# A change to a kernel

A Trainium2 kernel in raw Bass. Each change is traced through the code before it is run; then its result is given, and at the end why.

## The kernel

This version passes the check below.

~~~python
import concourse.bass as bass
from concourse import mybir
from contextlib import ExitStack
TABLES = 39
def build_tower(nc, dense_t, ids, tables, w1_fwd, w1_rev, b1, w2_t, b2, w_top1, b_top1, w_top2,
                b_top2, w_top3, y_out):
    F32, F32R, I32 = mybir.dt.float32, mybir.dt.float32r, mybir.dt.int32
    ALU = mybir.AluOpType
    ACT = mybir.ActivationFunctionType
    AX = mybir.AxisListType.X
    P = 128
    BATCH, FIELDS = ids.shape
    D = tables[0].shape[1]
    S = b1.shape[0]
    BLOCKS = BATCH // P
    TILES = 4
    STEPS_PER_BLOCK = D // TILES
    STEPS = BLOCKS * STEPS_PER_BLOCK
    LEAD = 2
    SHIFTS = (FIELDS + 1) // 2
    PAIRS = FIELDS * SHIFTS
    KS = P // FIELDS
    KR = KS * FIELDS
    KT = -(-SHIFTS // KS)
    k_rows = [min(KR, PAIRS - KR * t) for t in range(KT)]
    WIDE = FIELDS + SHIFTS - 1
    STEP_X0 = FIELDS * TILES
    NS = TILES * P
    PAIR = 2
    GM = 4
    KINDS = "AVAVAAVAAV"
    NG = len(KINDS)
    groups = [(g, min(GM, FIELDS - GM * g)) for g in range(NG)]
    V_GROUPS = [x for x in groups if KINDS[x[0]] == "V"]
    A_GROUPS = [x for x in groups if KINDS[x[0]] == "A"]
    NV, NA = len(V_GROUPS), len(A_GROUPS)
    V_OPS = sum(n for _, n in V_GROUPS)
    ADDS = NA - 2
    V_RING, A_RING = 2, 4
    assert (TILES * NV) % V_RING == 0 and (TILES * NA) % A_RING == 0
    assert KINDS[-1] == "V" and GM * NG >= FIELDS and all(n == GM for _, n in A_GROUPS)
    T_AT = 20
    STAGE_AT = T_AT - 3
    X0T_AT = T_AT + 2
    L1_AT = [11, 14, 18, 21, 25, 28, 32]
    PAIRS_AT = [at - 3 for at in L1_AT]
    RELU_AT = L1_AT[-1] + 1
    LO_AT = RELU_AT + 2
    P1_AT = 3
    FINISH_AT = [(2, 1), (2, 2), (2, 3), (3, 0), (3, 1)]
    HID1, HID2 = w_top1.shape[1], w_top2.shape[1]
    C1, C2 = HID1 // P, HID2 // P
    DENSE = dense_t.shape[0]
    ctx = ExitStack()
    with ctx:
        def sb(name, shape, dt=F32):
            return ctx.enter_context(nc.sbuf_tensor(name, shape, dt))
        def pb(name, shape):
            return ctx.enter_context(nc.psum_tensor(name, shape, F32))
        def sem(name):
            return ctx.enter_context(nc.semaphore(name))
        ids_sb = sb("ids_sb", [P, BLOCKS * FIELDS], I32)
        ids_blk = sb("ids_blk", [P, FIELDS], I32)
        rows = sb("rows", [P, FIELDS * D])
        x0 = sb("x0", [P, STEPS * STEP_X0])
        x0_step = sb("x0_step", [P, STEP_X0])
        x0_t = sb("x0_t", [PAIR * FIELDS, TILES // PAIR, P])
        scratch = nc.dram_tensor("x0_scratch", (WIDE, NS), F32, kind="Internal").ap()
        near = sb("near", [KR, NS])
        far = sb("far", [KR, KT, NS])
        pairs = sb("pairs", [KR, KT, NS])
        ident = sb("ident", [P, P])
        ones = sb("ones", [P, P])
        w1f = sb("w1f", [KR, KT, S])
        w1r = sb("w1r", [KR, KT, S])
        w1s = sb("w1s", [KR, KT, S])
        w2 = sb("w2", [S, FIELDS * S])
        w2_hi = sb("w2_hi", [S, FIELDS * S], F32R)
        w2_lo = sb("w2_lo", [S, FIELDS * S], F32R)
        b1c = sb("b1c", [S, 1])
        b2r = sb("b2r", [P, S])
        x1 = sb("x1", [S, NS])
        x1_hi = sb("x1_hi", [S, NS], F32R)
        x1_lo = sb("x1_lo", [S, NS], F32R)
        prod = sb("prod", [P, NA, GM * S])
        psum_g = sb("psum_g", [P, 2, GM * S])
        acc = sb("acc", [P, 2, 2 * S])
        fold = sb("fold", [P, GM * S])
        total = sb("total", [P, S])
        p1 = sb("p1", [S, STEPS * P])
        p2 = sb("p2", [P, STEPS * S])
        p1_t = sb("p1_t", [S, BATCH])
        p2_n = sb("p2_n", [P, BLOCKS, S])
        p2_t = sb("p2_t", [S, BATCH])
        dense = sb("dense", [DENSE, BATCH])
        wt1 = sb("wt1", [P, 2, HID1])
        wt1_dense = sb("wt1_dense", [DENSE, HID1])
        wt2 = sb("wt2", [P, C1, HID2])
        wt3 = sb("wt3", [P, C2])
        bt1 = sb("bt1", [P, C1])
        bt2 = sb("bt2", [P, C2])
        hid1 = sb("hid1", [P, C1, BATCH])
        hid2 = sb("hid2", [P, C2, BATCH])
        y_sb = sb("y_sb", [1, BATCH])
        yv = [pb(f"yv{i}", [P, GM * S]) for i in range(V_RING)]
        ya = [pb(f"ya{i}", [P, GM * S]) for i in range(A_RING)]
        x0_ps = pb("x0_ps", [PAIR * FIELDS, TILES // PAIR * P])
        x1_ps = pb("x1_ps", [P, NS])
        ids_in = sem("ids_in")
        w1_in = sem("w1_in")
        w2_in = sem("w2_in")
        bias_in = sem("bias_in")
        mlp_in = sem("mlp_in")
        ones_set = sem("ones_set")
        ident_set = sem("ident_set")
        ids_staged = sem("ids_staged")
        rows_in = sem("rows_in")
        x0_ready = sem("x0_ready")
        w1_fold = sem("w1_fold")
        w2_hi_set = sem("w2_hi_set")
        w2_lo_set = sem("w2_lo_set")
        x0_staged = sem("x0_staged")
        x0t_full = sem("x0t_full")
        x0t_set = sem("x0t_set")
        scratch_in = sem("scratch_in")
        factors_in = sem("factors_in")
        pairs_done = sem("pairs_done")
        l1_done = sem("l1_done")
        x1_done = sem("x1_done")
        hi_done = sem("hi_done")
        lo_done = sem("lo_done")
        p1_done = sem("p1_done")
        ya_full = sem("ya_full")
        yv_full = sem("yv_full")
        prod_done = sem("prod_done")
        added = sem("added")
        macs = sem("macs")
        fold_a = sem("fold_a")
        fold_b = sem("fold_b")
        fold_c = sem("fold_c")
        fold_d = sem("fold_d")
        p2_done = sem("p2_done")
        p_sums = sem("p_sums")
        p2t_full = sem("p2t_full")
        p2t_set = sem("p2t_set")
        h1_full = sem("h1_full")
        h1_set = sem("h1_set")
        h2_full = sem("h2_full")
        h2_set = sem("h2_set")
        y_full = sem("y_full")
        y_set = sem("y_set")
        y_stored = sem("y_stored")
        def x0_scalar(i, q, m):
            return x0[:, bass.ds(i * STEP_X0 + (m * TILES + q), 1)]
        def w2_cols(w, g, n):
            return w[:, GM * g * S:(GM * g + n) * S]
        block = ctx.enter_context(nc.Block())
        @block.sync
        def _(sp):
            sp.dma_start(ids_sb[:].rearrange("p (k f) -> p k f", f=FIELDS),
                         ids.rearrange("(k p) f -> p k f", p=P)).then_inc(ids_in, 16)
            full = KR * (KT - 1)
            for dst, src in ((w1f, w1_fwd), (w1r, w1_rev)):
                sp.dma_start(dst[:, 0:KT - 1, :],
                             src[0:full, :].rearrange("(t p) s -> p t s", p=KR)).then_inc(w1_in, 16)
                sp.dma_start(dst[0:k_rows[-1], KT - 1, :], src[full:PAIRS, :]).then_inc(w1_in, 16)
            sp.dma_start(b1c[:], b1.rearrange("(s a) -> s a", a=1)).then_inc(bias_in, 16)
            sp.dma_start(b2r[:], b2.partition_broadcast(P)).then_inc(bias_in, 16)
            sp.dma_start(w2[:], w2_t).then_inc(w2_in, 16)
            sp.dma_start(dense[:], dense_t).then_inc(mlp_in, 16)
            sp.dma_start(wt1[:], w_top1[0:2 * P, :].rearrange("(k p) n -> p k n", p=P)).then_inc(mlp_in, 16)
            sp.dma_start(wt1_dense[:], w_top1[2 * P:2 * P + DENSE, :]).then_inc(mlp_in, 16)
            sp.dma_start(wt2[:], w_top2.rearrange("(k p) n -> p k n", p=P)).then_inc(mlp_in, 16)
            sp.dma_start(wt3[:], w_top3).then_inc(mlp_in, 16)
            sp.dma_start(bt1[:], b_top1).then_inc(mlp_in, 16)
            sp.dma_start(bt2[:], b_top2).then_inc(mlp_in, 16)
            def spread_factors(i):
                sp.wait_ge(x0t_set, i + 1)
                for r in range(PAIR):
                    to = scratch.rearrange("f (j r b) -> f j r b", r=PAIR, b=P)[:, :, r, :]
                    of = x0_t[r * FIELDS:(r + 1) * FIELDS]
                    sp.dma_start(to[0:FIELDS], of).then_inc(scratch_in, 16)
                    sp.dma_start(to[FIELDS:WIDE], of[0:WIDE - FIELDS]).then_inc(scratch_in, 16)
                sp.wait_ge(scratch_in, (i + 1) * (32 * PAIR))
                if not (isinstance(i, int) and i == 0):
                    sp.wait_ge(l1_done, i)
                for j in range(KS):
                    part = slice(j * FIELDS, (j + 1) * FIELDS)
                    n = len(range(j, SHIFTS, KS))
                    src = bass.AP(scratch.tensor, j * NS, [[NS, FIELDS], [KS * NS, n], [1, NS]])
                    sp.dma_start(near[part, :], scratch[0:FIELDS, :]).then_inc(factors_in, 16)
                    sp.dma_start(far[part, 0:n, :], src).then_inc(factors_in, 16)
            spread_factors(0)
            with nc.sync.Fori(1, STEPS) as i:
                spread_factors(i)
            sp.wait_ge(y_set, 1)
            sp.dma_start(y_out.rearrange("b a -> a b"), y_sb[:]).then_inc(y_stored, 16)
            sp.wait_ge(y_stored, 16)
        @block.gpsimd
        def _(pool):
            def stage_ids(blk):
                nc.gpsimd.tensor_copy(ids_blk[:], ids_sb[:, bass.ds(blk * FIELDS, FIELDS)]).then_inc(ids_staged, 1)
                pool.wait_ge(ids_staged, blk + 1)
            def gather(fields):
                for f in fields:
                    nc.gpsimd.indirect_dma_start(
                        out=rows[:, f * D:(f + 1) * D], out_offset=None, in_=tables[f],
                        in_offset=bass.IndirectOffsetOnAxis(ap=ids_blk[:, f:f + 1], axis=0)).then_inc(rows_in, 16)
            def spread_x0(blk):
                pool.wait_ge(rows_in, (blk + 1) * (16 * FIELDS))
                n = STEPS_PER_BLOCK * STEP_X0
                nc.gpsimd.tensor_copy(
                    x0[:, bass.ds(blk * n, n)].rearrange("p (k f t) -> p k f t", k=STEPS_PER_BLOCK, t=TILES),
                    rows[:].rearrange("p (f k t) -> p k f t", k=STEPS_PER_BLOCK, t=TILES)
                ).then_inc(x0_ready, STEPS_PER_BLOCK)
            def add_tile(i, q, fields=()):
                tile = i * TILES + q
                out = psum_g[:, q % 2, :]
                for j in range(ADDS):
                    pool.wait_ge(prod_done, tile * NA + (j + 2))
                    if j == 0:
                        if not (isinstance(i, int) and i == 0 and q < 2):
                            pool.wait_ge(fold_a, tile - 1)
                        before = prod[:, 0, :]
                    else:
                        pool.wait_ge(added, tile * ADDS + j)
                        before = out
                    nc.gpsimd.tensor_tensor(out, before, prod[:, j + 1, :], ALU.add).then_inc(added, 1)
                    gather(fields[j::ADDS])
            def steps_and_block(steps, blk, fields):
                tiles, n = len(steps) * TILES, len(fields)
                for k, i in enumerate(steps):
                    for q in range(TILES):
                        at = k * TILES + q
                        add_tile(i, q, fields[at * n // tiles:(at + 1) * n // tiles])
                spread_x0(blk)
            pool.wait_ge(ids_in, 16)
            stage_ids(0)
            gather(range(FIELDS))
            nc.gpsimd.memset(ones[:], 1.0).then_inc(ones_set, 1)
            pool.wait_ge(ones_set, 1)
            nc.gpsimd.affine_select(out=ident[:], in_=ones[:], compare_op=ALU.is_equal, fill=0.0, base=0,
                                    pattern=[[-1, P]], channel_multiplier=1).then_inc(ident_set, 1)
            spread_x0(0)
            pool.wait_ge(x0_ready, STEPS_PER_BLOCK)
            stage_ids(1)
            gather(range(FIELDS // 2))
            steps_and_block(range(STEPS_PER_BLOCK - LEAD), 1, range(FIELDS // 2, FIELDS))
            with nc.gpsimd.Fori(2, BLOCKS) as blk:
                pool.wait_ge(x0_ready, blk * STEPS_PER_BLOCK)
                stage_ids(blk)
                first = blk * STEPS_PER_BLOCK - (STEPS_PER_BLOCK + LEAD)
                steps_and_block([first + k for k in range(STEPS_PER_BLOCK)], blk, range(FIELDS))
            with nc.gpsimd.Fori(STEPS - STEPS_PER_BLOCK - LEAD, STEPS) as i:
                for q in range(TILES):
                    add_tile(i, q)
        @block.tensor
        def _(pe):
            def transpose_x0(i):
                pe.wait_ge(x0_staged, i + 1)
                if not (isinstance(i, int) and i == 0):
                    pe.wait_ge(x0t_set, i)
                n = PAIR * FIELDS
                for j in range(TILES // PAIR):
                    last = nc.tensor.transpose(x0_ps[0:n, j * P:(j + 1) * P], x0_step[:, j * n:(j + 1) * n], ident[:])
                last.then_inc(x0t_full, 1)
            def layer1(i, t):
                pe.wait_ge(pairs_done, i * KT + (t + 1))
                if t == 0 and not (isinstance(i, int) and i == 0):
                    pe.wait_ge(x1_done, i)
                n = k_rows[t]
                last = nc.tensor.matmul(x1_ps[:], w1s[0:n, t, :], pairs[0:n, t, :],
                                        start=(t == 0), stop=(t == KT - 1))
                if t == KT - 1:
                    last.then_inc(l1_done, 1)
            def layer2(i, q, g, n):
                tile = i * TILES + q
                static = isinstance(i, int)
                if KINDS[g] == "V":
                    k = V_GROUPS.index((g, n))
                    if not (static and tile * NV + k < V_RING):
                        back = k - V_RING
                        done = sum(m for _, m in V_GROUPS[:back % NV + 1]) + (back // NV) * V_OPS
                        pe.wait_ge(macs, tile * V_OPS + done)
                    bank, full = yv[(q * NV + k) % V_RING], yv_full
                else:
                    k = A_GROUPS.index((g, n))
                    if not (static and tile * NA + k < A_RING):
                        pe.wait_ge(prod_done, tile * NA + (k - A_RING + 1))
                    bank, full = ya[(q * NA + k) % A_RING], ya_full
                out = bank[:, 0:n * S]
                hi, lo = x1_hi[:, q * P:(q + 1) * P], x1_lo[:, q * P:(q + 1) * P]
                nc.tensor.matmul(out, hi, w2_cols(w2_hi, g, n), start=True, stop=False)
                nc.tensor.matmul(out, hi, w2_cols(w2_lo, g, n), start=False, stop=False)
                nc.tensor.matmul(out, lo, w2_cols(w2_hi, g, n), start=False, stop=True).then_inc(full, 1)
            def step(i, ahead):
                for q in range(TILES):
                    if q == 0:
                        pe.wait_ge(lo_done, i * 2 + 1)
                    if q == TILES - 1:
                        pe.wait_ge(lo_done, i * 2 + 2)
                    for g, n in groups:
                        layer2(i, q, g, n)
                        at = q * NG + g
                        if ahead > 1 and at == T_AT:
                            transpose_x0(i + 2)
                        if ahead > 0 and at in L1_AT:
                            layer1(i + 1, L1_AT.index(at))
            pe.wait_ge(ident_set, 1)
            transpose_x0(0)
            transpose_x0(1)
            pe.wait_ge(w1_fold, 2)
            for t in range(KT):
                layer1(0, t)
            pe.wait_ge(w2_hi_set, 1)
            pe.wait_ge(w2_lo_set, 1)
            step(0, 2)
            with nc.tensor.Fori(1, STEPS - 2) as i:
                step(i, 2)
            step(STEPS - 2, 1)
            step(STEPS - 1, 0)
            pe.wait_ge(mlp_in, 16 * 7)
            pe.wait_ge(p_sums, 2)
            for k in range(BLOCKS):
                last = nc.tensor.transpose(x1_ps[:, k * P:(k + 1) * P], p2_n[:, k, :], ident[:])
            last.then_inc(p2t_full, 1)
            for c in range(C1):
                cols = slice(c * P, (c + 1) * P)
                nc.tensor.matmul(ya[c][:], wt1[:, 0, cols], p1_t[:], start=True, stop=False)
                nc.tensor.matmul(ya[c][:], wt1_dense[:, cols], dense[:], start=False, stop=False)
                pe.wait_ge(p2t_set, 1)
                nc.tensor.matmul(ya[c][:], wt1[:, 1, cols], p2_t[:], start=False, stop=True).then_inc(h1_full, 1)
            for k in range(C1):
                pe.wait_ge(h1_set, k + 1)
                for c in range(C2):
                    last = nc.tensor.matmul(yv[c][:], wt2[:, k, c * P:(c + 1) * P], hid1[:, k, :],
                                            start=(k == 0), stop=(k == C1 - 1))
                    if k == C1 - 1:
                        last.then_inc(h2_full, 1)
            for k in range(C2):
                pe.wait_ge(h2_set, k + 1)
                last = nc.tensor.matmul(x1_ps[0:1, :], wt3[:, k:k + 1], hid2[:, k, :],
                                        start=(k == 0), stop=(k == C2 - 1))
            last.then_inc(y_full, 1)
        @block.scalar
        def _(act):
            def stage_x0(i):
                act.wait_ge(x0_ready, i + 1)
                if not (isinstance(i, int) and i == 0):
                    act.wait_ge(x0t_full, i)
                nc.scalar.copy(x0_step[:].rearrange("p (t f) -> p f t", t=TILES),
                               x0[:, bass.ds(i * STEP_X0, STEP_X0)].rearrange("p (f t) -> p f t", t=TILES)
                               ).then_inc(x0_staged, 1)
            def copy_x0t(i):
                act.wait_ge(x0t_full, i + 1)
                if not (isinstance(i, int) and i == 0):
                    act.wait_ge(scratch_in, i * (32 * PAIR))
                    act.wait_ge(factors_in, i * (32 * KS))
                nc.scalar.copy(x0_t[:].rearrange("p j b -> p (j b)"), x0_ps[:]).then_inc(x0t_set, 1)
            def relu_x1(i):
                act.wait_ge(l1_done, i + 1)
                if not (isinstance(i, int) and i == 0):
                    act.wait_ge(lo_done, i * 2)
                    act.wait_ge(p1_done, i)
                nc.scalar.activation(x1[:], x1_ps[:], ACT.Relu, bias=b1c[:, 0:1]).then_inc(x1_done, 1)
            def split_hi(i, part):
                cols = slice(0, NS - P) if part == 0 else slice(NS - P, NS)
                act.wait_ge(x1_done, i + 1)
                if not (isinstance(i, int) and i == 0):
                    act.wait_ge(yv_full, i * (TILES * NV) - (NV if part == 0 else 0))
                nc.scalar.copy(x1_hi[:, cols], x1[:, cols]).then_inc(hi_done, 1)
            def products(i, q, k):
                g, n = A_GROUPS[k]
                tile = i * TILES + q
                act.wait_ge(ya_full, tile * NA + (k + 1))
                if not (isinstance(i, int) and tile == 0):
                    if k <= ADDS:
                        act.wait_ge(added, (tile - 1) * ADDS + max(k, 1))
                    else:
                        act.wait_ge(fold_a, tile)
                bank = ya[(q * NA + k) % A_RING]
                for j in range(n):
                    last = nc.scalar.activation(prod[:, k, j * S:(j + 1) * S], bank[:, j * S:(j + 1) * S],
                                                ACT.Copy, scale=x0_scalar(i, q, GM * g + j))
                last.then_inc(prod_done, 1)
            def step(i, ahead):
                for q in range(TILES):
                    for g, n in groups:
                        if KINDS[g] == "A":
                            products(i, q, A_GROUPS.index((g, n)))
                        at = q * NG + g
                        if ahead > 1 and at == STAGE_AT:
                            stage_x0(i + 2)
                        if ahead > 1 and at == X0T_AT:
                            copy_x0t(i + 2)
                        if ahead > 0 and at == RELU_AT:
                            relu_x1(i + 1)
                            split_hi(i + 1, 0)
                if ahead > 0:
                    split_hi(i + 1, 1)
            stage_x0(0)
            copy_x0t(0)
            stage_x0(1)
            copy_x0t(1)
            act.wait_ge(w2_in, 16)
            nc.scalar.copy(w2_hi[:], w2[:]).then_inc(w2_hi_set, 1)
            act.wait_ge(bias_in, 32)
            relu_x1(0)
            split_hi(0, 0)
            split_hi(0, 1)
            step(0, 2)
            with nc.scalar.Fori(1, STEPS - 2) as i:
                step(i, 2)
            step(STEPS - 2, 1)
            step(STEPS - 1, 0)
            act.wait_ge(p2t_full, 1)
            nc.scalar.copy(p2_t[:], x1_ps[:]).then_inc(p2t_set, 1)
            act.wait_ge(mlp_in, 16 * 7)
            for c in range(C1):
                act.wait_ge(h1_full, c + 1)
                nc.scalar.activation(hid1[:, c, :], ya[c][:], ACT.Relu, bias=bt1[:, c:c + 1]).then_inc(h1_set, 1)
            for c in range(C2):
                act.wait_ge(h2_full, c + 1)
                nc.scalar.activation(hid2[:, c, :], yv[c][:], ACT.Relu, bias=bt2[:, c:c + 1]).then_inc(h2_set, 1)
            act.wait_ge(y_full, 1)
            nc.scalar.copy(y_sb[:], x1_ps[0:1, :]).then_inc(y_set, 1)
        @block.vector
        def _(dve):
            def multiply_pairs(i, t):
                if t == 0:
                    dve.wait_ge(factors_in, i * (32 * KS) + 32 * KS)
                    if not (isinstance(i, int) and i == 0):
                        dve.wait_ge(l1_done, i)
                n = k_rows[t]
                nc.vector.tensor_tensor(pairs[0:n, t, :], near[0:n, :], far[0:n, t, :],
                                        ALU.mult).then_inc(pairs_done, 1)
            def split_lo(i, part):
                cols = slice(0, NS - P) if part == 0 else slice(NS - P, NS)
                dve.wait_ge(hi_done, i * 2 + (part + 1))
                nc.vector.tensor_tensor(x1_lo[:, cols], x1[:, cols], x1_hi[:, cols], ALU.subtract).then_inc(lo_done, 1)
            def sum_x1(i):
                dve.wait_ge(x1_done, i + 1)
                nc.vector.tensor_reduce(p1[:, bass.ds(i * P, P)], x1[:].rearrange("s (q b) -> s b q", b=P),
                                        AX, ALU.add).then_inc(p1_done, 1)
            def mac_group(i, q, k, first):
                g, n = V_GROUPS[k]
                tile = i * TILES + q
                dve.wait_ge(yv_full, tile * NV + (k + 1))
                bank = yv[(q * NV + k) % V_RING]
                for j in range(n):
                    op = sum(m for _, m in V_GROUPS[:k]) + j
                    half = acc[:, q % 2, (op % 2) * S:(op % 2 + 1) * S]
                    y = bank[:, j * S:(j + 1) * S]
                    x = x0_scalar(i, q, GM * g + j)
                    if op == 0:
                        nc.vector.scalar_tensor_tensor(out=half, in0=y, scalar=x, in1=b2r[:], op0=ALU.mult,
                                                       op1=ALU.add).then_inc(macs, 1)
                    elif op == 1:
                        nc.vector.tensor_scalar(half, y, x, None, ALU.mult).then_inc(macs, 1)
                    else:
                        dve.wait_ge(macs, tile * V_OPS + (op - 1))
                        nc.vector.scalar_tensor_tensor(out=half, in0=y, scalar=x, in1=half, op0=ALU.mult,
                                                       op1=ALU.add).then_inc(macs, 1)
                    if (k, j) in FINISH_AT and not (first and q == 0):
                        part = FINISH_AT.index((k, j))
                        if q > 0:
                            finish_tile(i, q - 1, part)
                        else:
                            finish_tile(i - 1, TILES - 1, part)
            def finish_tile(i, q, part):
                tile = i * TILES + q
                begun = isinstance(i, int) and tile == 0
                if part == 0:
                    dve.wait_ge(added, (tile + 1) * ADDS)
                    dve.wait_ge(prod_done, (tile + 1) * NA)
                    if not begun:
                        dve.wait_ge(fold_d, tile)
                    nc.vector.tensor_tensor(fold[:], psum_g[:, q % 2, :], prod[:, NA - 1, :], ALU.add).then_inc(fold_a, 1)
                if part == 1:
                    dve.wait_ge(fold_a, tile + 1)
                    nc.vector.tensor_tensor(fold[:, 0:2 * S], fold[:, 0:2 * S], fold[:, 2 * S:4 * S], ALU.add).then_inc(fold_b, 1)
                if part == 2:
                    dve.wait_ge(fold_b, tile + 1)
                    dve.wait_ge(macs, (tile + 1) * V_OPS)
                    nc.vector.tensor_tensor(fold[:, 0:2 * S], fold[:, 0:2 * S], acc[:, q % 2, :], ALU.add).then_inc(fold_c, 1)
                if part == 3:
                    dve.wait_ge(fold_c, tile + 1)
                    if not begun:
                        dve.wait_ge(p2_done, tile)
                    nc.vector.tensor_tensor(total[:], fold[:, 0:S], fold[:, S:2 * S], ALU.add).then_inc(fold_d, 1)
                if part == 4:
                    dve.wait_ge(fold_d, tile + 1)
                    out = p2[:, bass.ds(i * S, S)]
                    if q == 0:
                        nc.vector.tensor_scalar(out, total[:], 0.0, None, ALU.max).then_inc(p2_done, 1)
                    else:
                        dve.wait_ge(p2_done, tile)
                        nc.vector.scalar_tensor_tensor(out=out, in0=total[:], scalar=0.0, in1=out, op0=ALU.max,
                                                       op1=ALU.add).then_inc(p2_done, 1)
            def step(i, first, ahead):
                for q in range(TILES):
                    for g, n in groups:
                        if KINDS[g] == "V":
                            mac_group(i, q, V_GROUPS.index((g, n)), first)
                        at = q * NG + g
                        if at == P1_AT:
                            sum_x1(i)
                        if ahead > 0 and at in PAIRS_AT:
                            multiply_pairs(i + 1, PAIRS_AT.index(at))
                        if ahead > 0 and at == LO_AT:
                            split_lo(i + 1, 0)
                if ahead > 0:
                    split_lo(i + 1, 1)
            dve.wait_ge(w1_in, 16 * 4)
            nc.vector.tensor_tensor(w1s[:, 0:KT - 1, :], w1f[:, 0:KT - 1, :], w1r[:, 0:KT - 1, :],
                                    ALU.add).then_inc(w1_fold, 1)
            dve.wait_ge(w1_fold, 1)
            nc.vector.tensor_copy(w1s[0:FIELDS, 0, :], w1f[0:FIELDS, 0, :])
            nc.vector.tensor_tensor(w1s[0:k_rows[-1], KT - 1, :], w1f[0:k_rows[-1], KT - 1, :],
                                    w1r[0:k_rows[-1], KT - 1, :], ALU.add).then_inc(w1_fold, 1)
            dve.wait_ge(w2_hi_set, 1)
            nc.vector.tensor_tensor(w2_lo[:], w2[:], w2_hi[:], ALU.subtract).then_inc(w2_lo_set, 1)
            dve.wait_ge(bias_in, 32)
            for t in range(KT):
                multiply_pairs(0, t)
            split_lo(0, 0)
            split_lo(0, 1)
            step(0, True, 1)
            with nc.vector.Fori(1, STEPS - 1) as i:
                step(i, False, 1)
            step(STEPS - 1, False, 0)
            for part in range(len(FINISH_AT)):
                finish_tile(STEPS - 1, TILES - 1, part)
            dve.wait_ge(p1_done, STEPS)
            nc.vector.tensor_reduce(p1_t[:].rearrange("s (k b) -> s k b", b=P),
                                    p1[:].rearrange("s (k j b) -> s k b j", k=BLOCKS, b=P),
                                    AX, ALU.add).then_inc(p_sums, 1)
            dve.wait_ge(p2_done, STEPS * TILES)
            nc.vector.tensor_reduce(p2_n[:], p2[:].rearrange("p (k j s) -> p k s j", k=BLOCKS, s=S),
                                    AX, ALU.add).then_inc(p_sums, 1)
def kernel(**inputs):
    import numpy as np
    import concourse.bacc as bacc
    from concourse import mybir as mb
    from concourse.bass_utils import run_bass_kernel_spmd
    fields = TABLES
    shifts = (fields + 1) // 2
    m = np.tile(np.arange(fields), shifts)
    far = (m + np.repeat(np.arange(shifts), fields)) % fields
    w1 = np.asarray(inputs["L0_rec_W1"])
    def columns(a):
        return np.asarray(a).reshape(-1, 128).T
    arrays = {
        "dense_t": np.asarray(inputs["dense_ctx"]).T,
        "ids": inputs["ids"],
        **{f"tbl_{f}": inputs[f"tbl_{f}"] for f in range(fields)},
        "w1_fwd": w1[:, m, far].T,
        "w1_rev": w1[:, far, m].T,
        "b1": inputs["L0_rec_b1"],
        "w2_t": np.asarray(inputs["L0_rec_W2"]).transpose(1, 2, 0).reshape(128, -1),
        "b2": inputs["L0_rec_b2"],
        "w_top1": inputs["W_top1"], "b_top1": columns(inputs["b_top1"]),
        "w_top2": inputs["W_top2"], "b_top2": columns(inputs["b_top2"]),
        "w_top3": columns(inputs["W_top3"]),
    }
    arrays = {k: np.ascontiguousarray(a) for k, a in arrays.items()}
    batch = arrays["ids"].shape[0]
    nc = bacc.Bacc("TRN2", target_bir_lowering=False, num_devices=1)
    aps = {k: nc.dram_tensor(k, a.shape, mb.dt.from_np(a.dtype), kind="ExternalInput").ap() for k, a in arrays.items()}
    tables = [aps.pop(f"tbl_{f}") for f in range(fields)]
    y_out = nc.dram_tensor("y_out", (batch, 1), mb.dt.float32, kind="ExternalOutput").ap()
    build_tower(nc, tables=tables, y_out=y_out, **aps)
    result = run_bass_kernel_spmd(nc, [arrays], core_ids=[0])
    return result.results[0]["y_out"]
~~~

## The check

Each version is built for the chip and then run in the instruction-level simulator with its race detector on. The run must end, and the outputs must be finite and agree with the reference within bounds. A version can fail by a data race, a semaphore race, a deadlock, NaN or inf, wrong values, a read of memory that it has not written, or a refusal by the build. The simulator fills memory that was never written with NaN and refuses most reads of bytes that still belong to an earlier tile.

## Change 1, to the kernel above

~~~diff
--- before.py
+++ after.py
@@ -43,10 +43,11 @@
     STAGE_AT = T_AT - 3
     X0T_AT = T_AT + 2
     L1_AT = [11, 14, 18, 21, 25, 28, 32]
-    PAIRS_AT = [at - 3 for at in L1_AT]
+    PAIRS_AT = [at - 4 for at in L1_AT]
     RELU_AT = L1_AT[-1] + 1
     LO_AT = RELU_AT + 2
     P1_AT = 3
+    FAR0_BY = "VAVVAAA"
     FINISH_AT = [(2, 1), (2, 2), (2, 3), (3, 0), (3, 1)]
     HID1, HID2 = w_top1.shape[1], w_top2.shape[1]
     C1, C2 = HID1 // P, HID2 // P
@@ -61,8 +62,9 @@
             return ctx.enter_context(nc.semaphore(name))
         ids_sb = sb("ids_sb", [P, BLOCKS * FIELDS], I32)
         ids_blk = sb("ids_blk", [P, FIELDS], I32)
-        rows = sb("rows", [P, FIELDS * D])
+        rows = sb("rows", [P, WIDE * D])
         x0 = sb("x0", [P, STEPS * STEP_X0])
+        factors0 = sb("factors0", [P, KT + 1, TILES * KR])
         x0_step = sb("x0_step", [P, STEP_X0])
         x0_t = sb("x0_t", [PAIR * FIELDS, TILES // PAIR, P])
         scratch = nc.dram_tensor("x0_scratch", (WIDE, NS), F32, kind="Internal").ap()
@@ -106,6 +108,7 @@
         ya = [pb(f"ya{i}", [P, GM * S]) for i in range(A_RING)]
         x0_ps = pb("x0_ps", [PAIR * FIELDS, TILES // PAIR * P])
         x1_ps = pb("x1_ps", [P, NS])
+        far0_banks = yv + ya
         ids_in = sem("ids_in")
         w1_in = sem("w1_in")
         w2_in = sem("w2_in")
@@ -119,6 +122,13 @@
         w1_fold = sem("w1_fold")
         w2_hi_set = sem("w2_hi_set")
         w2_lo_set = sem("w2_lo_set")
+        wrap_set = sem("wrap_set")
+        near0_laid = sem("near0_laid")
+        far0_laid_a = sem("far0_laid_a")
+        far0_laid_v = sem("far0_laid_v")
+        near0_full = sem("near0_full")
+        near0_set = sem("near0_set")
+        far0_full = sem("far0_full")
         x0_staged = sem("x0_staged")
         x0t_full = sem("x0t_full")
         x0t_set = sem("x0t_set")
@@ -150,6 +160,11 @@
         y_full = sem("y_full")
         y_set = sem("y_set")
         y_stored = sem("y_stored")
+        def factor0_rows(shift, n):
+            return bass.AP(rows, (shift or 0) * D, [[WIDE * D, P], [1, TILES], [0 if shift is None else D, n],
+                                                    [D, FIELDS]])
+        def factor0_slot(slot, n):
+            return factors0[:, slot, :].rearrange("p (q j m) -> p q j m", q=TILES, j=KS)[:, :, 0:n, :]
         def x0_scalar(i, q, m):
             return x0[:, bass.ds(i * STEP_X0 + (m * TILES + q), 1)]
         def w2_cols(w, g, n):
@@ -175,22 +190,20 @@
             sp.dma_start(bt1[:], b_top1).then_inc(mlp_in, 16)
             sp.dma_start(bt2[:], b_top2).then_inc(mlp_in, 16)
             def spread_factors(i):
-                sp.wait_ge(x0t_set, i + 1)
+                sp.wait_ge(x0t_set, i)
                 for r in range(PAIR):
                     to = scratch.rearrange("f (j r b) -> f j r b", r=PAIR, b=P)[:, :, r, :]
                     of = x0_t[r * FIELDS:(r + 1) * FIELDS]
                     sp.dma_start(to[0:FIELDS], of).then_inc(scratch_in, 16)
                     sp.dma_start(to[FIELDS:WIDE], of[0:WIDE - FIELDS]).then_inc(scratch_in, 16)
-                sp.wait_ge(scratch_in, (i + 1) * (32 * PAIR))
-                if not (isinstance(i, int) and i == 0):
-                    sp.wait_ge(l1_done, i)
+                sp.wait_ge(scratch_in, i * (32 * PAIR))
+                sp.wait_ge(l1_done, i)
                 for j in range(KS):
                     part = slice(j * FIELDS, (j + 1) * FIELDS)
                     n = len(range(j, SHIFTS, KS))
                     src = bass.AP(scratch.tensor, j * NS, [[NS, FIELDS], [KS * NS, n], [1, NS]])
                     sp.dma_start(near[part, :], scratch[0:FIELDS, :]).then_inc(factors_in, 16)
                     sp.dma_start(far[part, 0:n, :], src).then_inc(factors_in, 16)
-            spread_factors(0)
             with nc.sync.Fori(1, STEPS) as i:
                 spread_factors(i)
             sp.wait_ge(y_set, 1)
@@ -211,7 +224,7 @@
                 n = STEPS_PER_BLOCK * STEP_X0
                 nc.gpsimd.tensor_copy(
                     x0[:, bass.ds(blk * n, n)].rearrange("p (k f t) -> p k f t", k=STEPS_PER_BLOCK, t=TILES),
-                    rows[:].rearrange("p (f k t) -> p k f t", k=STEPS_PER_BLOCK, t=TILES)
+                    rows[:, 0:FIELDS * D].rearrange("p (f k t) -> p k f t", k=STEPS_PER_BLOCK, t=TILES)
                 ).then_inc(x0_ready, STEPS_PER_BLOCK)
             def add_tile(i, q, fields=()):
                 tile = i * TILES + q
@@ -243,6 +256,10 @@
                                     pattern=[[-1, P]], channel_multiplier=1).then_inc(ident_set, 1)
             spread_x0(0)
             pool.wait_ge(x0_ready, STEPS_PER_BLOCK)
+            pool.wait_ge(x0_staged, 1)
+            pool.wait_ge(near0_laid, 1)
+            pool.wait_ge(far0_laid_a, FAR0_BY.count("A"))
+            pool.wait_ge(far0_laid_v, FAR0_BY.count("V"))
             stage_ids(1)
             gather(range(FIELDS // 2))
             steps_and_block(range(STEPS_PER_BLOCK - LEAD), 1, range(FIELDS // 2, FIELDS))
@@ -256,10 +273,15 @@
                     add_tile(i, q)
         @block.tensor
         def _(pe):
+            def transpose_factor0(bank, slot, n):
+                for q in range(TILES):
+                    last = nc.tensor.transpose(bank[0:n, q * P:(q + 1) * P],
+                                               factors0[:, slot, q * KR:q * KR + n], ident[:])
+                return last
             def transpose_x0(i):
-                pe.wait_ge(x0_staged, i + 1)
-                if not (isinstance(i, int) and i == 0):
-                    pe.wait_ge(x0t_set, i)
+                pe.wait_ge(x0_staged, i)
+                if not (isinstance(i, int) and i == 1):
+                    pe.wait_ge(x0t_set, i - 1)
                 n = PAIR * FIELDS
                 for j in range(TILES // PAIR):
                     last = nc.tensor.transpose(x0_ps[0:n, j * P:(j + 1) * P], x0_step[:, j * n:(j + 1) * n], ident[:])
@@ -307,10 +329,24 @@
                         if ahead > 0 and at in L1_AT:
                             layer1(i + 1, L1_AT.index(at))
             pe.wait_ge(ident_set, 1)
-            transpose_x0(0)
-            transpose_x0(1)
+            pe.wait_ge(near0_laid, 1)
+            transpose_factor0(x1_ps, KT, KR).then_inc(near0_full, 1)
             pe.wait_ge(w1_fold, 2)
             for t in range(KT):
+                if FAR0_BY[t] == "V":
+                    pe.wait_ge(far0_laid_v, FAR0_BY[:t + 1].count("V"))
+                else:
+                    pe.wait_ge(far0_laid_a, FAR0_BY[:t + 1].count("A"))
+                if t >= len(far0_banks):
+                    pe.wait_ge(pairs_done, t - len(far0_banks) + 1)
+                transpose_factor0(far0_banks[t % len(far0_banks)], t, k_rows[t]).then_inc(far0_full, 1)
+                if t == 2:
+                    transpose_x0(1)
+                if t == 3:
+                    pe.wait_ge(near0_set, 1)
+                if t >= 3:
+                    layer1(0, t - 3)
+            for t in range(KT - 3, KT):
                 layer1(0, t)
             pe.wait_ge(w2_hi_set, 1)
             pe.wait_ge(w2_lo_set, 1)
@@ -345,17 +381,19 @@
         @block.scalar
         def _(act):
             def stage_x0(i):
-                act.wait_ge(x0_ready, i + 1)
-                if not (isinstance(i, int) and i == 0):
-                    act.wait_ge(x0t_full, i)
-                nc.scalar.copy(x0_step[:].rearrange("p (t f) -> p f t", t=TILES),
-                               x0[:, bass.ds(i * STEP_X0, STEP_X0)].rearrange("p (f t) -> p f t", t=TILES)
-                               ).then_inc(x0_staged, 1)
+                if isinstance(i, int) and i == 1:
+                    act.wait_ge(rows_in, 16 * FIELDS)
+                    of = rows[:, 0:FIELDS * D].rearrange("p (f d) -> p f d", d=D)[:, :, TILES:2 * TILES]
+                else:
+                    act.wait_ge(x0_ready, i + 1)
+                    act.wait_ge(x0t_full, i - 1)
+                    of = x0[:, bass.ds(i * STEP_X0, STEP_X0)].rearrange("p (f t) -> p f t", t=TILES)
+                nc.scalar.copy(x0_step[:].rearrange("p (t f) -> p f t", t=TILES), of).then_inc(x0_staged, 1)
             def copy_x0t(i):
-                act.wait_ge(x0t_full, i + 1)
-                if not (isinstance(i, int) and i == 0):
-                    act.wait_ge(scratch_in, i * (32 * PAIR))
-                    act.wait_ge(factors_in, i * (32 * KS))
+                act.wait_ge(x0t_full, i)
+                if not (isinstance(i, int) and i == 1):
+                    act.wait_ge(scratch_in, (i - 1) * (32 * PAIR))
+                    act.wait_ge(factors_in, (i - 1) * (32 * KS))
                 nc.scalar.copy(x0_t[:].rearrange("p j b -> p (j b)"), x0_ps[:]).then_inc(x0t_set, 1)
             def relu_x1(i):
                 act.wait_ge(l1_done, i + 1)
@@ -398,12 +436,21 @@
                             split_hi(i + 1, 0)
                 if ahead > 0:
                     split_hi(i + 1, 1)
-            stage_x0(0)
-            copy_x0t(0)
-            stage_x0(1)
-            copy_x0t(1)
             act.wait_ge(w2_in, 16)
             nc.scalar.copy(w2_hi[:], w2[:]).then_inc(w2_hi_set, 1)
+            act.wait_ge(rows_in, 16 * FIELDS)
+            nc.scalar.copy(factor0_slot(KT, KS), factor0_rows(None, KS)).then_inc(near0_laid, 1)
+            act.wait_ge(wrap_set, 1)
+            for t in range(KT):
+                if FAR0_BY[t] == "A":
+                    n = k_rows[t] // FIELDS
+                    nc.scalar.copy(factor0_slot(t, n), factor0_rows(KS * t, n)).then_inc(far0_laid_a, 1)
+                if t == 1:
+                    act.wait_ge(near0_full, 1)
+                    nc.scalar.copy(near[:], x1_ps[0:KR, :]).then_inc(near0_set, 1)
+                    stage_x0(1)
+                if t == KT - 2:
+                    copy_x0t(1)
             act.wait_ge(bias_in, 32)
             relu_x1(0)
             split_hi(0, 0)
@@ -427,13 +474,18 @@
         @block.vector
         def _(dve):
             def multiply_pairs(i, t):
-                if t == 0:
-                    dve.wait_ge(factors_in, i * (32 * KS) + 32 * KS)
-                    if not (isinstance(i, int) and i == 0):
+                n = k_rows[t]
+                if isinstance(i, int) and i == 0:
+                    if t == 0:
+                        dve.wait_ge(near0_set, 1)
+                    dve.wait_ge(far0_full, t + 1)
+                    far_t = far0_banks[t % len(far0_banks)][0:n, :]
+                else:
+                    if t == 0:
+                        dve.wait_ge(factors_in, i * (32 * KS))
                         dve.wait_ge(l1_done, i)
-                n = k_rows[t]
-                nc.vector.tensor_tensor(pairs[0:n, t, :], near[0:n, :], far[0:n, t, :],
-                                        ALU.mult).then_inc(pairs_done, 1)
+                    far_t = far[0:n, t, :]
+                nc.vector.tensor_tensor(pairs[0:n, t, :], near[0:n, :], far_t, ALU.mult).then_inc(pairs_done, 1)
             def split_lo(i, part):
                 cols = slice(0, NS - P) if part == 0 else slice(NS - P, NS)
                 dve.wait_ge(hi_done, i * 2 + (part + 1))
@@ -521,6 +573,15 @@
             dve.wait_ge(w2_hi_set, 1)
             nc.vector.tensor_tensor(w2_lo[:], w2[:], w2_hi[:], ALU.subtract).then_inc(w2_lo_set, 1)
             dve.wait_ge(bias_in, 32)
+            dve.wait_ge(rows_in, 16 * (WIDE - FIELDS))
+            nc.vector.tensor_copy(rows[:, FIELDS * D:WIDE * D],
+                                  rows[:, 0:(WIDE - FIELDS) * D]).then_inc(wrap_set, 1)
+            dve.wait_ge(wrap_set, 1)
+            dve.wait_ge(rows_in, 16 * FIELDS)
+            for t in range(KT):
+                if FAR0_BY[t] == "V":
+                    n = k_rows[t] // FIELDS
+                    nc.vector.tensor_copy(factor0_slot(t, n), factor0_rows(KS * t, n)).then_inc(far0_laid_v, 1)
             for t in range(KT):
                 multiply_pairs(0, t)
             split_lo(0, 0)
~~~

### Trace

1. The diff, hunk by hunk.
 - `PAIRS_AT` moves from at-3 to at-4; `FAR0_BY = "VAVVAAA"` is new.
 - `rows` grows to WIDE*D columns. `factors0` [128, KT+1, TILES*KR] is new. `far0_banks = yv + ya`.
 - New semaphores: wrap_set, near0_laid, far0_laid_a, far0_laid_v, near0_full, near0_set, far0_full.
 - Helpers `factor0_rows` and `factor0_slot`.
 - SP: `spread_factors(0)` is removed and its waits are renumbered.
 - Pool: `spread_x0` reads a slice of `rows`; four waits precede `stage_ids(1)`.
 - PE: `transpose_factor0` fills x1_ps and the six banks; `transpose_x0(0)` is gone.
 - ACT: `stage_x0(0)` and `copy_x0t(0)` are gone, `stage_x0(1)` reads `rows`, and laying copies plus the `near` copy are added.
 - DVE: `multiply_pairs(0, t)` reads PSUM; the wrap copy and laying copies are added.

2. Constants. FIELDS=39, SHIFTS=20, PAIRS=780, KS=3, KR=117, KT=7, k_rows = six of 117 then 78, WIDE=58, NS=512. A groups are 0,2,4,5,7,8 (NA=6) and V groups are 1,3,6,9 (NV=4). Copying x1_ps [128,512] into p2_t sets BATCH=512, so BLOCKS=4. D is not printed.

3. Space. With D=16, HID1=512 and HID2=256 (the most that four `ya` and two `yv` banks serve), the tensors add up as follows. ids 780, rows 3712, x0 9984, factors0 14976, x0_step and x0_t 1648, near/far/pairs 30720, ident and ones 1024, w1 10752, w2 59904, biases 516, x1 trio 6144, prod 12288, psum_g 4096, acc/fold/total 4608, p1 and p2 16384, p1_t/p2_n/p2_t/dense 8192, wt1/wt1_dense/wt2 10240, small weights 32, hid1/hid2/y 14336. The sum is 210336 bytes, against about 208 KiB usable by the Trainium skill's SBUF page. It fits under those dimensions. For any other D the total changes. PSUM gains no tensor.

4. Are the factor patterns right? `factor0_rows(KS*t, n)` reads `rows[p, (3t+j+m)*D+q]`. The last slot has t=6, n=2, so its highest field is 18+1+38=57, inside 58. The partition step is one row, 58*D. The old code took `far` row j*39+m of tile t from scratch row m+j+3t, which is the same field. The slot for t=6 holds columns q*117 to q*117+77, which is what `q * KR:q * KR + n` transposes. Output column q*128+b equals scratch's (j r b) order. Fields 39 to 57 are written by the wrap copy. These patterns close.

5. Is the wrap copy ordered after its gathers? `dve.wait_ge(rows_in, 16 * (WIDE - FIELDS))` waits for 304 while Pool has issued 39 gathers on one semaphore, up to 624. The Trainium skill's DMA page warns that with several DMAs in flight on one semaphore, engine completions of a later one can fill the count before an earlier one has landed. Count 304 therefore does not prove that fields 0 to 18 landed. The following `dve.wait_ge(rows_in, 16 * FIELDS)` comes after the copy and does not help it. This is a possible fault; whether the detector separates increments of one queue is not shown.

6. Renumbered counters. `stage_x0(1)` makes x0_staged 1 and `transpose_x0(1)` waits for 1. `copy_x0t(1)` waits x0t_full 1 and SP trip 1 waits x0t_set 1. For i=2, staging waits x0t_full 1, the transpose waits x0t_set 1, and the copy waits scratch_in 64 and factors_in 96, exactly one trip's increments. At the last i all are the old values less one trip. SP's `l1_done >= i` guards `near` and `far`. `multiply_pairs(1, 0)` waits factors_in 96. All close.

7. Is there a start-up cycle? ACT lays near; PE waits near0_laid, transposes into x1_ps and raises near0_full. DVE wraps once w2_hi_set, bias and rows are in, then lays t=0,2,3. ACT lays t=1, copies near and stages x0(1), then lays t=4 and t=5. PE issues `transpose_x0(1)` after t=2, which meets `copy_x0t(1)` after ACT's t=5. At t=3 PE waits near0_set, then layer1(0,0) waits pairs_done 1, which DVE gives after far0_full 1. At t=6 PE reuses yv[0] after pairs_done 1. Totals at Pool are A=4 and V=3, as in the string. No cycle appears.

8. Banks. layer1(0,0) overwrites x1_ps after near0_set, so ACT's read is over. Layer 2's unguarded first uses of `yv` and `ya` follow layer1(0,6), which waits pairs_done 7, so every DVE read of those banks is done. Each multiply has one PSUM input, which is legal. Moving PAIRS_AT to 7,10,14,17,21,24,28 leaves every wait in place.

9. Overwriting `rows`. Pool's block 1 gathers wait for x0_staged 1, near0_laid 1 and all laying counts; the wrap read precedes the V layings through wrap_set. Closed.

10. Which waits left with the removed blocks? `stage_x0(0)` held `act.wait_ge(x0_ready, i + 1)`, and `stage_x0(1)` now waits `rows_in, 16 * FIELDS` instead. Who still needs x0_ready? `products` reads `scale=x0_scalar(i, q, GM * g + j)` and `mac_group` reads `x0_scalar` too; both read `x0`, written by Pool's `spread_x0(0)`, whose only signal is x0_ready.

11. ACT's route to products(0,0,0): w2_in, rows_in, wrap_set, near0_full, x0t_full, bias_in, l1_done, x1_done and ya_full 1. At tile 0 the `added` wait is skipped. The next x0_ready wait is `stage_x0(2)` at at=17, in tile q=1, after all six products of tile 0.

12. Is there an indirect route through PE or DVE? PE's waits on Pool come to ident_set alone, raised before `spread_x0(0)`. Its others come from ACT and DVE. DVE's early waits are w1_in, w1_fold, w2_hi_set, bias_in, rows_in, wrap_set, near0_set, far0_full, hi_done, yv_full, macs, x1_done, factors_in and l1_done. Its first wait on a Pool result after the spread is `added` in `finish_tile(0, 0, 0)`, called in q=1; mac_group(0,0,0) reads `x0` before that. rows_in is raised by the gathers and orders only `rows`.

13. In the old code the path was x0_ready, ACT staging, x0_staged, x0t_full, x0t_set, factors_in, pairs_done, so both readers were covered. The direct route bypasses it. Pool's write of `x0` block 0 and the tile 0 scalar reads by ACT and DVE have no ordering edge. Pool's own wait on x0_ready orders only Pool.

14. Weighing. The unordered `x0` accesses exist on every schedule and are a data race on SBUF, even if timing makes the values right. The partial rows_in count in step 5 ranks second; it would show as a semaphore race or as a race on `rows`. If Pool were late enough, `x0` could be read before it is written, but nothing makes that certain. The forecast is a data race on `x0`, between `spread_x0(0)` and the first layer 2 products or macs.

Verdict before the run: it fails with a data race (chance of passing: 5 in 100).

### Result

The version failed with a semaphore race.

~~~text
SemaphoreRace: DVE (I-3547) waits for semaphore $108 rows_in >= 304, which can be met by Pool (I-99) (incremented it to 16), Pool (I-102) (incremented it to 32), Pool (I-105) (incremented it to 48), Pool (I-108) (incremented it to 64), Pool (I-111) (incremented it to 80), Pool (I-114) (incremented it to 96), Pool (I-117) (incremented it to 112), Pool (I-120) (incremented it to 128), Pool (I-123) (incremented it to 144), Pool (I-126) (incremented it to 160), Pool (I-129) (incremented it to 176), Pool (I-132) (incremented it to 192), Pool (I-135) (incremented it to 208), Pool (I-138) (incremented it to 224), Pool (I-141) (incremented it to 240), Pool (I-144) (incremented it to 256), Pool (I-147) (incremented it to 272), Pool (I-150) (incremented it to 288), Pool (I-153) (incremented it to 304) and also by Pool (I-141) (incremented it to 240), Pool (I-144) (incremented it to 256), Pool (I-1
~~~

## Trying a fix

Step 5 found it: 304 is 19 of the 39 gathers Pool has in flight, and I-141 at 240 belongs to the cut second list. Only all 624 closes the wait. Step 13's unordered `x0` readers are mended too, with an x0_ready wait each on ACT and DVE.

~~~diff
--- before.py
+++ after.py
@@ -456,4 +456,5 @@
             split_hi(0, 0)
             split_hi(0, 1)
+            act.wait_ge(x0_ready, STEPS_PER_BLOCK)
             step(0, 2)
             with nc.scalar.Fori(1, STEPS - 2) as i:
@@ -574,9 +575,8 @@
             nc.vector.tensor_tensor(w2_lo[:], w2[:], w2_hi[:], ALU.subtract).then_inc(w2_lo_set, 1)
             dve.wait_ge(bias_in, 32)
-            dve.wait_ge(rows_in, 16 * (WIDE - FIELDS))
+            dve.wait_ge(rows_in, 16 * FIELDS)
             nc.vector.tensor_copy(rows[:, FIELDS * D:WIDE * D],
                                   rows[:, 0:(WIDE - FIELDS) * D]).then_inc(wrap_set, 1)
             dve.wait_ge(wrap_set, 1)
-            dve.wait_ge(rows_in, 16 * FIELDS)
             for t in range(KT):
                 if FAR0_BY[t] == "V":
@@ -587,4 +587,5 @@
             split_lo(0, 0)
             split_lo(0, 1)
+            dve.wait_ge(x0_ready, STEPS_PER_BLOCK)
             step(0, True, 1)
             with nc.vector.Fori(1, STEPS - 1) as i:
~~~

Count 624 needs every block 0 gather, and Pool issues the next gathers only after far0_laid_v reaches 3, behind this wait. Pool's `spread_x0(0)` depends on neither ACT nor DVE, so the x0_ready waits cannot close a cycle. The second x0_ready increment follows Pool's own wait on the first. The remaining risk is a hidden fault in the new PSUM transposes or the renumbered counts, which recount cleanly. Chance of passing: 88 in 100.

The patched version passed the check.

The run confirms that the four edits together pass; the version was not run on a chip. The 624 wait cures the reported fault. It gives up the start of the wrap copy while fields 19 to 38 are still landing, though the V layings waited for 624 already. The two `x0_ready` waits supply an edge that the printed code lacks, but no run reported that race or tested either wait alone.

## Why change 1 failed

The rule that decides it stands in the Trainium skill's DMA page: with several DMAs in flight on one semaphore, a partial count does not show which of them landed. Before the change only Pool waited on `rows_in`, at the full total of each block.

A chip could be harmed: that page records stale partitions on trn2 from such a wait, and here unlanded rows could be copied into fields 39 to 57 (not run).

The trace in hindsight. Step 14 went wrong. It ranked the `x0` accesses first because they "exist on every schedule", and put "The partial rows_in count in step 5" second. Step 5 had the right line and page, but closed with "whether the detector separates increments of one queue is not shown". The check's own text lists a semaphore race, and a wait that different increments can meet is there on every schedule too, since nothing orders the completions of the 39 gathers.

The wrap copy also precedes the reads of `x0` on ACT and DVE. ACT's, in `products` and `stage_x0(2)`, come after `act.wait_ge(wrap_set, 1)`, and DVE's, in `mac_group`, come after the wrap copy in program order. So the partial count is met first.

Steps 10 to 13 argue from printed code that `x0` lacks an edge; no run reports it. Step 12 has a slip: PE's other waits do not all come from ACT and DVE, because `pe.wait_ge(mlp_in, 16 * 7)` waits for SP's DMAs. It stands after the last `step`, so it gives the early reads of `x0` no edge. The byte sum of step 3 recounts to 210336.

To carry over. When several DMAs in flight share a semaphore, a wait for only some of their increments is a semaphore race, unless each increment that it does not count is ordered after the wait or after the increments that it counts. Rank it against other faults by which instruction comes first.
